# Re-timed slot schedule for the attention tail, with the two shared PSUM banks given new roles

A Trainium2 kernel in raw Bass, reviewed for correctness before it was run.

## The reference

~~~python
import numpy as np
import jax
import jax.numpy as jnp
def _softmax(x, axis=-1):
    return jax.nn.softmax(x, axis=axis)
def _gelu(x):
    return jax.nn.gelu(x, approximate=True)
def _silu(x):
    return jax.nn.silu(x)
def _sigmoid(x):
    return jax.nn.sigmoid(x)
def _layernorm(x, axis=-1, eps=1e-05):
    m = jnp.mean(x, axis=axis, keepdims=True)
    v = jnp.var(x, axis=axis, keepdims=True)
    return (x - m) / jnp.sqrt(v + eps)
def _scatter_add(tgt, idx, src, axis=0):
    return tgt.at[idx].add(src)
def _segment_sum(src, seg, n):
    return jax.ops.segment_sum(src, seg, n)
kernel_name = 'mk_seq_postln_d1_jaxref_r8_546702'
def setup_inputs(seed: int=0):
    np.random.seed(seed)
    _w = jnp.asarray
    def _L0_attn_setup():
        import jax, jax.numpy as jnp
        import numpy as np
        B, T, E, H, W = (2, 256, 128, 16, 128)
        D = E // H
        SCALE = 1.0 / float(np.sqrt(D))
        def _sliding_window_mask(t, window):
            i = jnp.arange(t)[:, None]
            j = jnp.arange(t)[None, :]
            return (j <= i) & (j >= i - window + 1)
        key = jax.random.key(seed)
        k1, k2, k3 = jax.random.split(key, 3)
        x = jax.random.normal(k1, (B, T, E), dtype=jnp.float32)
        w_qkv = jax.random.normal(k2, (3 * E, E), dtype=jnp.float32) * 0.02
        w_out = jax.random.normal(k3, (E, E), dtype=jnp.float32) * 0.02
        return {'x': x, 'w_qkv': w_qkv, 'w_out': w_out}
    _L0_attn_in = _L0_attn_setup()
    def _L0_ffn_setup():
        import jax, jax.numpy as jnp
        import numpy as np
        D, H, E, K = (128, 128, 8, 2)
        def _moe(x, router_w, w_in, b_in, w_out, b_out):
            B, S, Dm = x.shape
            T = B * S
            x2 = x.reshape(T, Dm)
            logits = x2 @ router_w
            probs = jax.nn.softmax(logits, axis=-1)
            top_p, top_e = jax.lax.top_k(probs, K)
            flat_e = top_e.reshape(-1)
            flat_p = top_p.reshape(-1)
            tok = jnp.repeat(jnp.arange(T), K)
            order = jnp.argsort(flat_e)
            se, sp, st = (flat_e[order], flat_p[order], tok[order])
            xd = x2[st]
            N = xd.shape[0]
            h = jnp.zeros((N, H), x.dtype)
            for e in range(E):
                m = (se == e)[:, None]
                h = h + jnp.where(m, jax.nn.gelu(xd @ w_in[e] + b_in[e]), 0.0)
            y = jnp.zeros((N, Dm), x.dtype)
            for e in range(E):
                m = (se == e)[:, None]
                y = y + jnp.where(m, h @ w_out[e] + b_out[e], 0.0)
            y = y * sp[:, None]
            out = jnp.zeros((T, Dm), x.dtype).at[st].add(y)
            return out.reshape(B, S, Dm)
        key = jax.random.key(seed)
        ks = jax.random.split(key, 5)
        s = lambda k, shape, scale: jax.random.normal(k, shape, dtype=jnp.float32) * scale
        return {'input_batch': s(ks[0], (2, 64, D), 1.0), 'router_w': s(ks[1], (D, E), D ** (-0.5)), 'w_in': s(ks[2], (E, D, H), D ** (-0.5)), 'b_in': jnp.zeros((E, H), jnp.float32), 'w_out': s(ks[3], (E, H, D), H ** (-0.5)), 'b_out': jnp.zeros((E, D), jnp.float32)}
    _L0_ffn_in = _L0_ffn_setup()
    _d = {'L0_attn_x': _L0_attn_in['x'], 'L0_attn_w_qkv': _L0_attn_in['w_qkv'], 'L0_attn_w_out': _L0_attn_in['w_out'], 'L0_ffn_router_w': _L0_ffn_in['router_w'], 'L0_ffn_w_in': _L0_ffn_in['w_in'], 'L0_ffn_b_in': _L0_ffn_in['b_in'], 'L0_ffn_w_out': _L0_ffn_in['w_out'], 'L0_ffn_b_out': _L0_ffn_in['b_out']}
    _x0 = _d['L0_attn_x']
    _d['L0_attn_x'] = jax.random.normal(jax.random.fold_in(jax.random.key(seed), 1), (8, 256, 128), dtype=_x0.dtype)
    del _x0
    return _d
def reference(L0_attn_x, L0_attn_w_qkv, L0_attn_w_out, L0_ffn_router_w, L0_ffn_w_in, L0_ffn_b_in, L0_ffn_w_out, L0_ffn_b_out):
    def _L0_attn_ref(x, w_qkv, w_out):
        import jax, jax.numpy as jnp
        import numpy as np
        B, T, E, H, W = (2, 256, 128, 16, 128)
        D = E // H
        SCALE = 1.0 / float(np.sqrt(D))
        def _sliding_window_mask(t, window):
            i = jnp.arange(t)[:, None]
            j = jnp.arange(t)[None, :]
            return (j <= i) & (j >= i - window + 1)
        b, t, e = x.shape
        qkv = x @ w_qkv.T
        q, k, v = jnp.split(qkv, 3, axis=-1)
        def to_heads(a):
            return a.reshape(b, t, H, D).transpose(0, 2, 1, 3)
        q, k, v = (to_heads(q), to_heads(k), to_heads(v))
        att = jnp.einsum('bhqd,bhkd->bhqk', q, k) * jnp.float32(SCALE)
        allowed = _sliding_window_mask(t, W)
        att = jnp.where(allowed[None, None], att, jnp.float32(-jnp.inf))
        att = jax.nn.softmax(att, axis=-1)
        out = jnp.einsum('bhqk,bhkd->bhqd', att, v)
        out = out.transpose(0, 2, 1, 3).reshape(b, t, e)
        return out @ w_out.T
    def _L0_ffn_ref(input_batch, router_w, w_in, b_in, w_out, b_out):
        import jax, jax.numpy as jnp
        import numpy as np
        D, H, E, K = (128, 128, 8, 2)
        def _moe(x, router_w, w_in, b_in, w_out, b_out):
            B, S, Dm = x.shape
            T = B * S
            x2 = x.reshape(T, Dm)
            logits = x2 @ router_w
            probs = jax.nn.softmax(logits, axis=-1)
            top_p, top_e = jax.lax.top_k(probs, K)
            flat_e = top_e.reshape(-1)
            flat_p = top_p.reshape(-1)
            tok = jnp.repeat(jnp.arange(T), K)
            order = jnp.argsort(flat_e)
            se, sp, st = (flat_e[order], flat_p[order], tok[order])
            xd = x2[st]
            N = xd.shape[0]
            h = jnp.zeros((N, H), x.dtype)
            for e in range(E):
                m = (se == e)[:, None]
                h = h + jnp.where(m, jax.nn.gelu(xd @ w_in[e] + b_in[e]), 0.0)
            y = jnp.zeros((N, Dm), x.dtype)
            for e in range(E):
                m = (se == e)[:, None]
                y = y + jnp.where(m, h @ w_out[e] + b_out[e], 0.0)
            y = y * sp[:, None]
            out = jnp.zeros((T, Dm), x.dtype).at[st].add(y)
            return out.reshape(B, S, Dm)
        return _moe(input_batch, router_w, w_in, b_in, w_out, b_out)
    x = L0_attn_x
    x = _layernorm(x + _L0_attn_ref(x, L0_attn_w_qkv, L0_attn_w_out), axis=-1)
    x = _layernorm(x + _L0_ffn_ref(x, L0_ffn_router_w, L0_ffn_w_in, L0_ffn_b_in, L0_ffn_w_out, L0_ffn_b_out), axis=-1)
    return x
_drawn_inputs = setup_inputs
def setup_inputs(seed=0):
    import zlib
    import numpy as np
    out = dict(_drawn_inputs(seed))
    spreads = {'L0_ffn_b_in': (0.0, 0.28), 'L0_ffn_b_out': (0.0, 0.1)}
    factors = {'L0_attn_w_qkv': 4.406, 'L0_attn_w_out': 3.755}
    for name, (base, spread) in spreads.items():
        noise = np.random.default_rng([zlib.crc32(name.encode()), seed]).standard_normal(out[name].shape)
        drawn = base * np.exp(spread * noise) if base else spread * noise
        out[name] = jnp.asarray(drawn.astype(out[name].dtype))
    for name, factor in factors.items():
        out[name] = (out[name] * factor).astype(out[name].dtype)
    return out
~~~

## The kernel before

This version passed the check below.

Parts that the change does not touch are left out, as marked.

~~~python
import concourse.bass as bass
from concourse import mybir
from contextlib import ExitStack
F32 = mybir.dt.float32
F32R = mybir.dt.float32r
BF16 = mybir.dt.bfloat16
ALU = mybir.AluOpType
ACT = mybir.ActivationFunctionType
X_AXIS = mybir.AxisListType.X
P = 128
B = 8
T = 256
E = 128
H = 16
D = E // H
NX = 8
PARTS = 3
PRODUCTS = ((0, 1), (0, 0), (0, 2), (1, 0), (1, 1), (2, 0))
ROWS = len(PRODUCTS) * D
KROWS = ROWS + PARTS
GB = 32
PAIRS = H // 2
QUADS = H // 4
TILES = B * T // P
CH = 512
CT = CH // P
NCH = B * T // CH
VW = 32
SCALE = 1.0 / float(D) ** 0.5
EPS = 1e-5
LOAD_WARM_UP = 8
MASKED = -(2.0 ** 100)
TWO_BF16_ONES = 1.0019378662109375
STACKS = 4
PICKED = 4
TURN_MAX, VALUES, S2, PV = 8, 12, 11, 15
COPY_O, TURN_O, TURN_ATTN, PROJECT_OUT, TURN_X1, LOGITS = 22, 23, 25, 26, 30, 31
PROJECT_QK, STACK = -14, -8
LAST_S1, LAST_S2 = 8 * B - 1, 8 * B - 1 + S2
SCORE_JOBS = {0: (False, 0), 1: (True, 0), 2: (True, 2), 4: (False, 4), 5: (True, 4), 6: (True, 6)}
JOBS = 2 * len(SCORE_JOBS)
FIRST_TWICE = LAST_S1 + 2 - S2 + (LAST_S1 - S2) % 2
def batch_at(slot, offset):
    b, r = divmod(slot - offset, 8)
    return b if r == 0 and 0 <= b < B else None
def pair_at(slot):
    n = slot - S2
    return divmod(n, PAIRS) if 0 <= n < B * PAIRS else None
def quad_at(slot):
    n, r = divmod(slot - PV, 2)
    return divmod(n, QUADS) if r == 0 and 0 <= n < B * QUADS else None
def jobs_at(slot):
    b, r = divmod(slot, 8)
    if b >= B or r not in SCORE_JOBS:
        return None
    second, pair = SCORE_JOBS[r]
    return b, second, pair, b * JOBS + 2 * list(SCORE_JOBS).index(r)
def attention_moe(nc, x_t, x, wqkv_t, wout_t, router_w, w_in, b_in_t, w_out, b_out, out):
    scratch = nc.dram_tensor("scratch", [2, 2, ROWS, 2, PAIRS * T], BF16, kind="Internal").ap()
    with ExitStack() as ctx:
        def sb(name, shape, dt=F32):
            return ctx.enter_context(nc.sbuf_tensor(name, shape, dt))
        def sem(name):
            return ctx.enter_context(nc.semaphore(name))
        score_banks = ctx.enter_context(nc.psum_tensor("score_banks", [P, 3, 512], F32))
        score_bank = [score_banks[:, i, :] for i in range(3)]
        st = ctx.enter_context(nc.psum_tensor("st", [P, 2, 512], F32))
        o_bank = ctx.enter_context(nc.psum_tensor("o_bank", [P, 512], F32))
        misc = [ctx.enter_context(nc.psum_tensor(f"misc{i}", [P, 512], F32)) for i in range(2)]
# ... lines 70 to 170 left out
        def pair_banks(n):
            return score_banks[:, 0:2, :] if n >= FIRST_TWICE and n % 2 == 0 else st
        block = ctx.enter_context(nc.Block())
        EARLY, LATE = slice(0, TILES // 2), slice(TILES // 2, TILES)
        def upper_half(ap):
            return ap.bitcast(BF16)[:, :, :, :, 1::2]
        picked_columns = ident_bf[:, :].rearrange("p (d r n) -> p n r d", d=D, r=2)[:, 0:PICKED, :, :]
        def pick_places(operand, part, a):
            return pick[:, operand, part, :, :].rearrange("p n (r c) -> p n r c", r=2)[:, :, :, a * D:(a + 1) * D]
        def picking_bank(n):
            return (st[:, 0, :], st[:, 1, :], o_bank[:, :])[n % 3]
        def max_stacks_in(b):
            return b // STACKS + (b % STACKS > 0)
        def stacks_in(b):
            return b // STACKS + (b % STACKS > 0)
        def projection_bank(b):
            return misc[1] if b == 1 else misc[0]
        @block.sync
        def _(sp):
            def copies(b, operand, part):
                places = [c for c, product in enumerate(PRODUCTS) if product[operand] == part]
                step = places[1] - places[0]
                at = scratch.offset + ((b % 2 * 2 + operand) * len(PRODUCTS) + places[0]) * E * T
                sp.dma_start(bass.AP(scratch.tensor, at, [[T, P], [step * E * T, len(places)], [1, T]]),
                             parts[b % 2][:, part, operand, :].unsqueeze(1).to_broadcast([P, len(places), T])).then_inc(scratch_written[b % 2], 16)
            def write_parts(b):
                if b >= 2:
                    if b == 2:
                        sp.wait_ge(first_stacked, 64)
                        sp.wait_ge(picked, PICKED)
                    else:
                        sp.wait_ge(stacked[(b - 2) % STACKS], 64 * stacks_in(b - 2))
                sp.wait_ge(part_top, b + 1)
# ... lines 204 to 207 left out
                copies(b, 1, 1)
                sp.wait_ge(part_low, b + 1)
                q_at, k_at = PRODUCTS.index((2, 0)), len(PRODUCTS) + PRODUCTS.index((0, 2))
                at = scratch.offset + (b % 2 * 2 * len(PRODUCTS) + q_at) * E * T
# ... lines 212 to 233 left out
            def stack_max(b):
                sp.wait_ge(max_copied, b + 1)
                for r in range(2):
                    sp.dma_start(qs[b % STACKS][64 * r + ROWS:64 * r + KROWS, :, :],
# ... lines 238 to 243 left out
            for i in range(PARTS):
                sp.dma_start(b_out_rows[i * GB:i * GB + PARTS * NX, :],
                             bass.AP(b_out.tensor, b_out.offset, [[0, PARTS], [E, NX], [1, E]])).then_inc(b_out_loaded, 16)
            write_parts(0)
            write_parts(1)
# ... lines 249 to 254 left out
            for slot in range(LAST_S1 + 2):
# ... lines 256 to 264 left out
                if slot == 10:
                    load_columns(2)
                    sp.dma_start(wout_sb[:, :], wout_t).then_inc(out_w_loaded, 16)
                    sp.dma_start(router_sb[:, :], router_w).then_inc(router_loaded, 16)
                    sp.dma_start(b_in_sb[:, :], b_in_t).then_inc(moe_w_loaded, 16)
                if slot == 25:
# ... lines 271 to 286 left out
        def _(pool):
# ... lines 288 to 361 left out
                                   pattern=[[0, 4], [-1, P]], channel_multiplier=1).then_inc(masked, 1)
            stack_b_out()
            for i in range(2, STACKS):
                pool.memset(ks[i], 1.0).then_inc(ones_late, 1)
            pool.wait_ge(half_ready, 1)
            for slot in range(LAST_S2 + 2):
                n = quad_at(slot + PV - S2 - 2)
                if n is not None:
                    mask_probs(*n)
                b = batch_at(slot, PROJECT_OUT + 1)
                if b is not None:
                    first_deviation(b)
            pool.wait_ge(gate_pad, 1)
            split_gates(0)
            first_deviation(B - 1)
            def second_deviation(c):
                for half in range(2):
                    two = slice(2 * half, 2 * half + 2)
                    pool.wait_ge(moments2_done, c * CT + 2 * half + 2)
# ... lines 381 to 388 left out
        def _(act):
            def exponentials(b, p):
# ... lines 391 to 395 left out
                nc.scalar.activation(probs[g][:, :, two, :].rearrange("p k j c -> p j k c"),
                                     pair_banks(PAIRS * b + p)[:, :, 0:3 * P].rearrange("p j (k c) -> p j k c", k=3), ACT.Exp, scale=SCALE).then_inc(exp_done, 1)
            def take_top(b):
                act.wait_ge(qk_projected, b + 1)
                if b >= 2:
                    act.wait_ge(scratch_written[b % 2], 80 * (b // 2))
                nc.scalar.activation(parts[b % 2][:, 0, :, :], projection_bank(b)[:, :].rearrange("p (a t) -> p a t", a=2), ACT.Copy).then_inc(part_top, 1)
            def take_middle(b):
                act.wait_ge(part_rest, b + 1)
                nc.scalar.activation(parts[b % 2][:, 1, :, :], projection_bank(b)[:, :].rearrange("p (a t) -> p a t", a=2), ACT.Copy).then_inc(part_mid, 1)
            def copy_max(b):
                act.wait_ge(max_turned, b + 1)
                if b == 2:
                    act.wait_ge(st_ready, PAIRS)
                elif b > 2:
                    act.wait_ge(max_stacked[(b - 2) % STACKS], 32 * max_stacks_in(b - 2))
                nc.scalar.activation(max_t[b % 2][:, :], misc[0][:, :].bitcast(BF16)[:, 0:T], ACT.Copy).then_inc(max_copied, 1)
            def pad_v(b):
                act.wait_ge(v_projected, b + 1)
                if b >= 2:
                    act.wait_ge(pv_done, QUADS * (b - 1))
                else:
                    act.wait_ge(v_ones, 8)
                for kt in range(2):
                    for s in range(2):
                        dst = v_sb[b % 2][:, kt, :, (D + 1) * s:(D + 1) * s + D].rearrange("p (t s j) c -> p t s j c", t=2, s=2)[:, :, s, :, :]
                        src = misc[1][:, kt * E:(kt + 1) * E].rearrange("p (t s j c) -> p t s j c", t=2, s=2, j=4)[:, :, s, :, :]
                        nc.scalar.activation(dst, src, ACT.Copy).then_inc(v_padded, 1)
            def copy_output(b):
                act.wait_ge(pv_done, QUADS * (b + 1))
                if b:
                    act.wait_ge(o_turned, b)
                nc.scalar.activation(o_t[:, :, :], o_bank[:, :].rearrange("p (t q) -> p t q", t=2), ACT.Copy).then_inc(o_copied, 1)
            def copy_attention(b):
                act.wait_ge(attn_turned, b + 1)
                if b:
                    act.wait_ge(projected, b)
                nc.scalar.activation(attn_t[:, :], misc[0][:, 0:T], ACT.Copy).then_inc(attn_copied, 1)
            def copy_x1(b):
                act.wait_ge(x1_turned, b + 1)
                if b:
                    act.wait_ge(x1_lo_done, b)
                    act.wait_ge(logits_ready, b)
                nc.scalar.activation(x1_t[:, :], misc[0][:, 0:T], ACT.Copy).then_inc(x1_copied, 1)
            def copy_logits(b):
                act.wait_ge(logits_ready, b + 1)
                nc.scalar.activation(logits[:, 2 * b:2 * b + 2, :],
                                     misc[0][:, 0:2 * NX].rearrange("p (n e) -> p n e", n=2), ACT.Copy).then_inc(logits_copied, 1)
            def route_exponentials(tiles, k):
                act.wait_ge(route_shifted, k)
                nc.scalar.activation(route[1][:, tiles, :], route[0][:, tiles, :], ACT.Exp).then_inc(route_exp, 1)
            def fill_picks():
                act.wait_ge(pick_zeroed, 1)
                act.wait_ge(consts_ready, 2)
                for a, (part, _) in enumerate(PRODUCTS):
                    nc.scalar.activation(pick_places(0, part, a), picked_columns, ACT.Copy).then_inc(picks_ready, 1)
            def take_even(n):
                act.wait_ge(picked, n + 1)
                nc.scalar.activation(stacks[0][0:ROWS, :, n, :], picking_bank(n)[0:ROWS, :].rearrange("p (o t) -> p o t", o=2), ACT.Copy).then_inc(even_stacked, 1)
            fill_picks()
            for b in range(2):
                take_top(b)
                take_middle(b)
            act.wait_ge(ones_ready, 1)
            for n in range(PICKED):
                take_even(n)
            for slot in range(LAST_S2 + 1):
                n = pair_at(slot)
                if n is not None:
                    exponentials(*n)
                for offset, piece in ((TURN_MAX, copy_max), (TURN_ATTN, copy_attention), (PROJECT_QK, take_top), (PROJECT_QK + 1, take_middle),
                                      (VALUES, pad_v), (COPY_O, copy_output), (TURN_X1, copy_x1), (LOGITS, copy_logits)):
                    b = batch_at(slot, offset)
                    if b is not None:
                        piece(b)
                if slot == LAST_S1 + 3:
                    route_exponentials(EARLY, 1)
            def gelu(c, e):
                n = c * NX + e
                act.wait_ge(hid_ready, n + 1)
                if n >= 2:
# ... lines 477 to 479 left out
            def copy_gates(c):
                act.wait_ge(gate_turned, c + 1)
                if c:
                    act.wait_ge(bias_ready, c)
                nc.scalar.activation(gate_t[:, :], gate_bank[0:PARTS * GB, :].bitcast(BF16)[:, 0:CH], ACT.Copy).then_inc(gate_copied, 1)
            def second_norm(c, n):
                if n == 0:
                    act.wait_ge(shift2_ready, c + 1)
                if n % 2 == 0 and c:
                    act.wait_ge(stored[n // 2], c * 16)
                nc.scalar.activation(y_sb[:, n, :], x1[:, c * CT + n, :], ACT.Identity, bias=shift2[:, n:n + 1], scale=rstd2[:, n:n + 1]).then_inc(y_normed, 1)
            gelu(0, 0)
            gelu(0, 1)
# ... lines 493 to 523 left out
        def _(dve):
# ... lines 525 to 532 left out
            def route_shift(tiles, last):
                wide = row_stat[0][:, tiles].unsqueeze(2).to_broadcast([P, TILES // 2, NX])
                dve.wait_ge(logits_copied, last + 1)
                link(nc.vector.tensor_reduce(row_stat[0][:, tiles], logits[:, tiles, :], X_AXIS, ALU.max))
                nc.vector.tensor_tensor(route[0][:, tiles, :], logits[:, tiles, :], wide, ALU.subtract).then_inc(route_shifted, 1)
            def choose(tiles, k, stage, meanwhile=None):
# ... lines 539 to 559 left out
                if stage == 3:
                    link(nc.vector.tensor_tensor(second, second, first, ALU.add), meanwhile)
                    nc.vector.tensor_tensor(gate[:, tiles, :], second, prob, ALU.mult).then_inc(gate_done, 1)
                    dve.wait_ge(gate_done, k)
            def take_low(b):
                p = parts[b % 2]
                dve.wait_ge(part_mid, b + 1)
                nc.vector.tensor_tensor(p[:, 2, :, :], projection_bank(b)[:, :].rearrange("p (a t) -> p a t", a=2), p[:, 1, :, :],
                                        ALU.subtract).then_inc(part_low, 1)
            def take_maxima(b, second, pair, job):
                top = max_parts[b % 2][:, :, :, 0, :]
                if job % JOBS == 0 and b >= 2:
                    dve.wait_ge(max_turned, b - 1)
                for r in range(2):
                    dve.wait_ge(scores_ready, job + r + 1)
                    bank = score_bank[(job + r) % 3]
                    if second:
                        nc.vector.tensor_reduce(top[:, 1, r, pair:pair + 2], bank[:, 0:384].rearrange("p (h c) -> p h c", h=2),
                                                X_AXIS, ALU.max, negate=True).then_inc(maxima, 1)
                    else:
                        nc.vector.tensor_reduce(top[:, 0, r, pair:pair + 4], bank[:, :].rearrange("p (h c) -> p h c", h=4),
                                                X_AXIS, ALU.max, negate=True).then_inc(maxima, 1)
            def split_max(b):
                part = max_parts[b % 2]
                upper = upper_half(part[:, :, :, :, :])
                dve.wait_ge(maxima, JOBS * (b + 1))
                nc.vector.tensor_tensor(part[:, :, :, 1, :], part[:, :, :, 0, :], upper[:, :, :, 0, :], ALU.subtract).then_inc(max_rested, 1)
                dve.wait_ge(max_rested, b + 1)
                nc.vector.tensor_tensor(part[:, :, :, 2, :], part[:, :, :, 1, :], upper[:, :, :, 1, :], ALU.subtract).then_inc(max_split, 1)
            def normalise(b):
                turned = misc[1][:, :].rearrange("p (n t j c) -> p n t j c", n=2, t=2, j=4)
                dve.wait_ge(o_turned, b + 1)
                if b:
                    dve.wait_ge(attn_turned, b)
                for n in range(2):
                    nc.vector.reciprocal(inv_sum[:, n, :].rearrange("p (t s j) -> p t j s", t=2, s=2),
                                         turned[:, n, :, :, D:2 * (D + 1):D + 1]).then_inc(sums_inverted, 1)
                dve.wait_ge(sums_inverted, 2 * b + 2)
                for n in range(2):
                    for t in range(2):
                        src = turned[:, n, t, :, 0:2 * (D + 1)].rearrange("p j (s c) -> p s j c", s=2)[:, :, :, 0:D]
                        inv = inv_sum[:, n, t * H // 2:(t + 1) * H // 2].rearrange("p (s j) -> p s j", s=2).unsqueeze(3).to_broadcast([P, 2, 4, D])
                        dst = attn[:, n, t * 64:(t + 1) * 64].rearrange("p (s j c) -> p s j c", s=2, j=4)
                        nc.vector.tensor_tensor(dst, src, inv, ALU.mult).then_inc(normed, 1)
            def first_residual(b):
                dve.wait_ge(projected, b + 1)
                dve.wait_ge(x_loaded[b // 2], 16)
                if b:
                    dve.wait_ge(x1_done, 2 * b)
                nc.vector.tensor_tensor(resid[:, :, :], misc[1][:, 0:T].rearrange("p (n e) -> p n e", n=2),
                                        x_sb[:, 2 * b:2 * b + 2, :], ALU.add).then_inc(resid_done, 1)
            def first_stats(b):
                dve.wait_ge(resid_done, b + 1)
                for n in range(2):
                    nc.vector.bn_stats(stats[:, n, :], resid[:, n, :]).then_inc(stats_done, 1)
            def first_moments(b):
                dve.wait_ge(stats_done, 2 * b + 2)
                for n in range(2):
                    nc.vector.bn_aggr(moments[:, n, :], stats[:, n, :]).then_inc(moments_done, 1)
            def first_norm(b):
                dve.wait_ge(rstd_done, b + 1)
                for n in range(2):
                    nc.vector.tensor_scalar(x1[:, 2 * b + n, :], resid[:, n, :], moments[:, n, 0:1], rstd[:, n:n + 1],
                                            ALU.subtract, ALU.mult).then_inc(x1_done, 1)
            def split_x1(b):
                cols = slice(b * T, (b + 1) * T)
                dve.wait_ge(x1_copied, b + 1)
                nc.vector.tensor_copy(x1_hi[:, cols], x1_t[:, :]).then_inc(x1_hi_done, 1)
                dve.wait_ge(x1_hi_done, b + 1)
                nc.vector.tensor_tensor(x1_lo[:, cols], x1_t[:, :], x1_hi[:, cols].bitcast(F32), ALU.subtract).then_inc(x1_lo_done, 1)
            def split_weights():
                dve.wait_ge(moe_w_loaded, 16 * 3)
# ... lines 632 to 654 left out
            fill_picks()
            for room in max_room:
                nc.vector.memset(room[:, :, :, :], 0.0).then_inc(max_room_zeroed, 1)
            dve.wait_ge(max_room_zeroed, 2)
            take_low(0)
            take_low(1)
            for n in range(PICKED):
                take_odd(n)
            for slot in range(LAST_S2 + 1):
                b = batch_at(slot, TURN_O + 1)
                if b is not None:
                    normalise(b)
                b = batch_at(slot, PROJECT_OUT + 1)
                if b is not None:
                    first_stats(b)
                    first_moments(b)
                b = batch_at(slot, TURN_X1 - 1)
                if b is not None:
                    first_norm(b)
                n = jobs_at(slot)
                if n is not None:
                    take_maxima(*n)
                b = batch_at(slot, TURN_MAX - 1)
                if b is not None:
                    split_max(b)
                b = batch_at(slot, PROJECT_OUT)
                if b is not None:
                    first_residual(b)
                b = batch_at(slot, PROJECT_QK + 2)
                if b is not None:
                    take_low(b)
                b = batch_at(slot, TURN_X1 + 1)
                if b is not None:
                    split_x1(b)
                if slot == LAST_S1 + 2:
                    split_weights()
                if slot == LAST_S1 + 1:
                    route_shift(EARLY, B // 2 - 1)
                if slot > LAST_S1 + 3 and slot <= LAST_S1 + 7:
                    choose(EARLY, 1, slot - LAST_S1 - 4)
            def token_rows(c, n):
                return x1[:, c * CT + n, :]
            def add_share(c, e, n):
                nc.vector.scalar_tensor_tensor(token_rows(c, n), y_bank[e % 4][:, n * E:(n + 1) * E], gate[:, c * CT + n, e:e + 1],
                                               token_rows(c, n), ALU.mult, ALU.add).then_inc(y_added, 1)
            def add_tile(c, e, n):
                if n == 0:
                    dve.wait_ge(y_ready, c * NX + e + 1)
                if e == NX - 2:
                    if n == 0:
                        dve.wait_ge(bias_added, c + 1)
                elif e:
                    dve.wait_ge(y_added, c * (NX * CT) + (e - 1) * CT + n + 1)
                add_share(c, e, n)
# ... lines 709 to 722 left out
            def add_bias(c):
                dve.wait_ge(bias_ready, c + 1)
                dve.wait_ge(y_added, c * (NX * CT) + (NX - 2) * CT)
                rows = x1[:, c * CT:(c + 1) * CT, :]
                nc.vector.tensor_tensor(rows, bias_bank[:, :].rearrange("p (n e) -> p n e", n=CT), rows, ALU.add).then_inc(bias_added, 1)
            def second_stats(c, half):
# ... lines 729 to 735 left out
            def second_norm(c, half):
                dve.wait_ge(rstd2_done, c * 2 + half + 1)
                dve.wait_ge(stored[half], c * 16)
                for n in (2 * half, 2 * half + 1):
                    nc.vector.tensor_scalar(y_sb[:, n, :], token_rows(c, n), moments2[:, n, 0:1], rstd2[:, n:n + 1],
                                            ALU.subtract, ALU.mult).then_inc(y_normed, 1)
            def second_shift(c):
                dve.wait_ge(rstd2_done, c * 2 + 2)
                nc.vector.scalar_tensor_tensor(shift2[:, :], moments2[:, :, 0], -1.0, rstd2[:, :], ALU.mult, ALU.mult).then_inc(shift2_ready, 1)
            first_stats(B - 2)
            first_moments(B - 2)
            first_norm(B - 2)
            add_expert(0, 0)
            split_x1(B - 2)
            add_expert(0, 1)
            normalise(B - 1)
            add_expert(0, 2)
            add_expert(0, 3)
            first_residual(B - 1)
            first_stats(B - 1)
            first_moments(B - 1)
            add_expert(0, 4)
            first_norm(B - 1)
# ... lines 759 to 763 left out
            second_shift(0)
            split_x1(B - 1)
            add_expert(1, 1)
            route_shift(LATE, B - 1)
# ... lines 768 to 788 left out
            second_norm(NCH - 1, 1)
        @block.tensor
        def _(pe):
            mm = nc.tensor.matmul
            def keep_warm(count, bank=o_bank[:, :]):
                for _ in range(count):
                    mm(bank, idle_rows[:, 0:P], idle_rows[:, :], start=True, stop=True)
            def project_qk(b):
                bank = projection_bank(b)
                for a in range(2):
                    last = mm(bank[:, a * T:(a + 1) * T], wqkv_sb[:, a * E:(a + 1) * E], x_t_sb[:, b * T:(b + 1) * T],
                              start=a == 0, stop=a == 1, skip_group_check=True)
                last.then_inc(qk_projected, 1)
            def subtract_top(b):
                pe.wait_ge(part_top, b + 1)
                mm(projection_bank(b)[:, :], minus_bf[:, :], parts[b % 2][:, 0, :, :], start=False, stop=True, skip_group_check=True).then_inc(part_rest, 1)
            def project_v(b):
                if b == 1:
                    pe.wait_ge(v_padded, 4)
                elif b:
                    pe.wait_ge(resid_done, b - 1)
                for kt in range(2):
                    at = b * T + kt * P
                    last = mm(misc[1][:, kt * E:(kt + 1) * E], x_t_sb[:, at:at + P], wqkv_sb[:, 2 * E:3 * E], start=True, stop=True)
                last.then_inc(v_projected, 1)
            def scores(b, second, pair, job):
                q, k = qs[b % STACKS], ks[b % STACKS]
                heads, width = (2, 192) if second else (4, P)
                if job == 0:
                    pe.wait_ge(even_stacked, PICKED)
# ... lines 819 to 854 left out
            def turned_scores(b, p):
                q, k = qs[b % STACKS], ks[b % STACKS]
                if b == 0 and p == 0:
                    pe.wait_ge(max_copied, 1)
                    pe.wait_ge(max_picks, 3)
                elif p == 0:
# ... lines 861 to 882 left out
            def weigh_values(b, g):
                t, s = g // 2, g % 2
                pe.wait_ge(masked, 2 * (QUADS * b + g) + 2)
                if g == 0:
                    pe.wait_ge(v_padded, 4 * b + 4)
                    if b:
                        pe.wait_ge(o_copied, b)
                for kt in range(2):
                    for j in range(4):
                        v = v_sb[b % 2][:, kt, 4 * g + j, :]
                        rows = slice(VW * j, VW * (j + 1))
                        if kt == 0:
                            last = mm(o_bank[rows, t * T:(t + 1) * T], v, probs[g][:, 0:2, j, :], start=s == 0, stop=s == 1, skip_group_check=True)
                        else:
                            last = mm(o_bank[rows, t * T + P:(t + 1) * T], v, probs[g][:, 2, j, :], start=False, stop=s == 1, skip_group_check=True)
                last.then_inc(pv_done, 1)
            def pick_pair(n):
                if n >= 3:
                    pe.wait_ge(even_stacked, n - 2)
                    pe.wait_ge(odd_stacked, n - 2)
                for operand in range(2):
                    for part in range(PARTS):
                        last = mm(picking_bank(n)[:, operand * T:(operand + 1) * T], pick[:, operand, part, n, :], parts[0][:, part, operand, :],
                                  start=operand + part == 0, stop=part == PARTS - 1, skip_group_check=True)
                last.then_inc(picked, 1)
            def turn_max(b):
                turned = misc[0][:, :].bitcast(BF16)
                if b >= 3:
                    pe.wait_ge(logits_copied, b - 2)
                elif b:
                    pe.wait_ge(part_low, b + 2)
                pe.wait_ge(max_split, b + 1)
                for n in range(2):
                    upper = max_room[b % 2][:, n, :, :].rearrange("p r c -> p (r c)").bitcast(BF16)[:, 1::2]
                    last = nc.tensor.transpose(turned[:, n * P:(n + 1) * P], upper, ident_bf[:, :])
                last.then_inc(max_turned, 1)
            def turn_output(b):
                if b + 1 < B:
                    pe.wait_ge(v_padded, 4 * b + 8)
                else:
                    pe.wait_ge(resid_done, b)
                pe.wait_ge(o_copied, b + 1)
                for n in range(2):
                    for t in range(2):
                        last = nc.tensor.transpose(misc[1][:, (2 * n + t) * P:(2 * n + t + 1) * P], o_t[:, t, n * P:(n + 1) * P], ident[:, :])
                last.then_inc(o_turned, 1)
            def turn_attention(b):
                if b + 2 < B:
                    pe.wait_ge(max_copied, b + 3)
                else:
                    pe.wait_ge(logits_copied, b)
                pe.wait_ge(normed, 4 * b + 4)
                for n in range(2):
                    last = nc.tensor.transpose(misc[0][:, n * P:(n + 1) * P], attn[:, n, :], ident[:, :])
                last.then_inc(attn_turned, 1)
            def project_out(b):
                pe.wait_ge(attn_copied, b + 1)
                for n in range(2):
                    last = mm(misc[1][:, n * E:(n + 1) * E], attn_t[:, n * P:(n + 1) * P], wout_sb[:, :], start=True, stop=True)
                last.then_inc(projected, 1)
            def turn_x1(b):
                if b + 5 < B:
                    pe.wait_ge(part_low, b + 6)
                pe.wait_ge(x1_done, 2 * b + 2)
                for n in range(2):
                    last = nc.tensor.transpose(misc[0][:, n * P:(n + 1) * P], x1[:, 2 * b + n, :], ident[:, :])
                last.then_inc(x1_turned, 1)
            def route_logits(b):
                pe.wait_ge(x1_copied, b + 1)
                for n in range(2):
                    last = mm(misc[0][:, n * NX:(n + 1) * NX], x1_t[:, n * P:(n + 1) * P], router_sb[:, :], start=True, stop=True)
                last.then_inc(logits_ready, 1)
            def first_layer(c, e):
                n = c * NX + e
                if n == 1:
                    pe.wait_ge(exp_done, B * PAIRS - 1)
                if n >= 2:
                    pe.wait_ge(gelu_done, n - 1)
                cols = slice(c * CH, (c + 1) * CH)
                for i, (w, xx) in enumerate(((w_in_lo, x1_hi), (w_in_hi, x1_lo), (w_in_hi, x1_hi))):
                    last = mm(hid_bank[e % 2], w[:, e, :], xx[:, cols], start=i == 0, stop=i == 2)
                last.then_inc(hid_ready, 1)
            def second_layer(c, e):
# ... lines 966 to 998 left out
            for b in range(2):
                pe.wait_ge(x_t_loaded[b], 16)
                project_qk(b)
                subtract_top(b)
            pe.wait_ge(picks_ready, 2 * len(PRODUCTS))
            pe.wait_ge(part_low, 1)
            for n in range(PICKED):
                pick_pair(n)
            pe.wait_ge(consts_ready, 7)
            for slot in range(LAST_S2 + 1):
                n = pair_at(slot)
                if n is not None:
                    turned_scores(*n)
                elif 0 < slot < S2:
                    keep_warm(2)
                b = batch_at(slot, TURN_MAX)
                if b is not None:
                    turn_max(b)
                b = batch_at(slot, TURN_ATTN)
                if b is not None:
                    if b == 0:
                        pe.wait_ge(out_w_loaded, 16)
                    turn_attention(b)
                b = batch_at(slot, PROJECT_OUT)
                if b is not None:
                    project_out(b)
                b = batch_at(slot, PROJECT_QK)
                if b is not None:
                    if b % 2 == 0:
                        pe.wait_ge(x_t_loaded[1 + b // 2], 16)
                    if b == 2:
                        pe.wait_ge(part_low, 2)
                    elif b < 5:
                        pe.wait_ge(max_copied, b - 2)
                    else:
                        pe.wait_ge(attn_copied, b - 4)
                    project_qk(b)
                b = batch_at(slot, VALUES)
                if b is not None:
                    project_v(b)
                b = batch_at(slot, TURN_X1)
                if b is not None:
                    turn_x1(b)
                b = batch_at(slot, TURN_O)
                if b is not None:
                    turn_output(b)
                b = batch_at(slot, LOGITS)
                if b is not None:
                    if b == 0:
                        pe.wait_ge(router_loaded, 16)
                    route_logits(b)
                n = quad_at(slot)
                if n is not None:
                    weigh_values(*n)
                b = batch_at(slot, PROJECT_QK + 1)
                if b is not None:
                    subtract_top(b)
                n = jobs_at(slot)
                if n is not None:
                    scores(*n)
                if slot > LAST_S1 + 1 and slot < LAST_S2 - 1:
                    keep_warm(2, hid_bank[0])
                if slot == LAST_S2 - 1:
                    pe.wait_ge(w_lo_done, 1)
                    first_layer(0, 0)
            weigh_values(B - 1, QUADS - 2)
            first_layer(0, 1)
            second_layer(0, 0)
            weigh_values(B - 1, QUADS - 1)
# ... lines 1068 to 1070 left out
            route_logits(B - 2)
            turn_output(B - 1)
            unit(0, 4)
            turn_attention(B - 1)
            unit(0, 5)
            project_out(B - 1)
            unit(0, 6)
            turn_gates(0)
            first_layer(0, 7)
            pe.wait_ge(resid_done, B)
            biases(0)
            second_layer(0, 6)
# ... lines 1083 to 1088 left out
            for e in range(2, NX):
                unit(1, e)
                if e == 4:
                    pe.wait_ge(logits_copied, B)
                    turn_gates(1)
                if e == 6:
# ... lines 1095 to 1105 left out
_OUT = (B, T, E)
def kernel(L0_attn_x, L0_attn_w_qkv, L0_attn_w_out, L0_ffn_router_w, L0_ffn_w_in, L0_ffn_b_in, L0_ffn_w_out, L0_ffn_b_out):
# ... lines 1108 to 1130 left out
    args = [nc.dram_tensor(name, a.shape, F32, kind="ExternalInput").ap() for name, a in arrays.items()]
    args.append(nc.dram_tensor("out", (B * T, E), F32, kind="ExternalOutput").ap())
# ... lines 1133 to 1136 left out
~~~

## The change

The change shortens the software pipeline from the attention output to the router. The output transpose moves to misc[0], while the attention transpose, the x1 transpose and the logits move to misc[1], so each bank carries one short chain per eight slots. Slot offsets are tightened, scores are issued first in each slot, and the waits that guard the two banks are rewritten for the new order. The split of x1 into high and low parts gets its own late offset, SPLIT_X1, and the hand-written tails after the loops are adjusted to match.

~~~diff
--- before.py
+++ after.py
@@ -32,11 +32,11 @@
 MASKED = -(2.0 ** 100)
 TWO_BF16_ONES = 1.0019378662109375
 STACKS = 4
 PICKED = 4
-TURN_MAX, VALUES, S2, PV = 8, 12, 11, 15
-COPY_O, TURN_O, TURN_ATTN, PROJECT_OUT, TURN_X1, LOGITS = 22, 23, 25, 26, 30, 31
-PROJECT_QK, STACK = -14, -8
+TURN_MAX, VALUES, S2, PV = 8, 10, 11, 15
+COPY_O, TURN_O, TURN_ATTN, PROJECT_OUT, TURN_X1, LOGITS, SPLIT_X1 = 21, 22, 23, 24, 28, 30, 34
+PROJECT_QK, SUBTRACT, STACK = -14, -12, -8
 LAST_S1, LAST_S2 = 8 * B - 1, 8 * B - 1 + S2
 SCORE_JOBS = {0: (False, 0), 1: (True, 0), 2: (True, 2), 4: (False, 4), 5: (True, 4), 6: (True, 6)}
 JOBS = 2 * len(SCORE_JOBS)
 FIRST_TWICE = LAST_S1 + 2 - S2 + (LAST_S1 - S2) % 2
@@ -182,8 +182,10 @@
         def max_stacks_in(b):
             return b // STACKS + (b % STACKS > 0)
         def stacks_in(b):
             return b // STACKS + (b % STACKS > 0)
+        def x1_bank(b):
+            return misc[1] if b + 1 < B else misc[0]
         def projection_bank(b):
             return misc[1] if b == 1 else misc[0]
         @block.sync
         def _(sp):
@@ -367,9 +369,9 @@
             for slot in range(LAST_S2 + 2):
                 n = quad_at(slot + PV - S2 - 2)
                 if n is not None:
                     mask_probs(*n)
-                b = batch_at(slot, PROJECT_OUT + 1)
+                b = batch_at(slot, PROJECT_OUT + 2)
                 if b is not None:
                     first_deviation(b)
             pool.wait_ge(gate_pad, 1)
             split_gates(0)
@@ -429,19 +431,19 @@
             def copy_attention(b):
                 act.wait_ge(attn_turned, b + 1)
                 if b:
                     act.wait_ge(projected, b)
-                nc.scalar.activation(attn_t[:, :], misc[0][:, 0:T], ACT.Copy).then_inc(attn_copied, 1)
+                nc.scalar.activation(attn_t[:, :], misc[1][:, 0:T], ACT.Copy).then_inc(attn_copied, 1)
             def copy_x1(b):
                 act.wait_ge(x1_turned, b + 1)
                 if b:
                     act.wait_ge(x1_lo_done, b)
                     act.wait_ge(logits_ready, b)
-                nc.scalar.activation(x1_t[:, :], misc[0][:, 0:T], ACT.Copy).then_inc(x1_copied, 1)
+                nc.scalar.activation(x1_t[:, :], x1_bank(b)[:, 0:T], ACT.Copy).then_inc(x1_copied, 1)
             def copy_logits(b):
                 act.wait_ge(logits_ready, b + 1)
                 nc.scalar.activation(logits[:, 2 * b:2 * b + 2, :],
-                                     misc[0][:, 0:2 * NX].rearrange("p (n e) -> p n e", n=2), ACT.Copy).then_inc(logits_copied, 1)
+                                     x1_bank(b)[:, 0:2 * NX].rearrange("p (n e) -> p n e", n=2), ACT.Copy).then_inc(logits_copied, 1)
             def route_exponentials(tiles, k):
                 act.wait_ge(route_shifted, k)
                 nc.scalar.activation(route[1][:, tiles, :], route[0][:, tiles, :], ACT.Exp).then_inc(route_exp, 1)
             def fill_picks():
@@ -462,10 +464,10 @@
             for slot in range(LAST_S2 + 1):
                 n = pair_at(slot)
                 if n is not None:
                     exponentials(*n)
-                for offset, piece in ((TURN_MAX, copy_max), (TURN_ATTN, copy_attention), (PROJECT_QK, take_top), (PROJECT_QK + 1, take_middle),
-                                      (VALUES, pad_v), (COPY_O, copy_output), (TURN_X1, copy_x1), (LOGITS, copy_logits)):
+                for offset, piece in ((TURN_MAX, copy_max), (PROJECT_QK, take_top), (VALUES + 1, pad_v), (SUBTRACT, take_middle),
+                                      (TURN_X1 + 1, copy_x1), (COPY_O, copy_output), (LOGITS, copy_logits), (TURN_ATTN, copy_attention)):
                     b = batch_at(slot, offset)
                     if b is not None:
                         piece(b)
                 if slot == LAST_S1 + 3:
@@ -586,9 +588,9 @@
                 nc.vector.tensor_tensor(part[:, :, :, 1, :], part[:, :, :, 0, :], upper[:, :, :, 0, :], ALU.subtract).then_inc(max_rested, 1)
                 dve.wait_ge(max_rested, b + 1)
                 nc.vector.tensor_tensor(part[:, :, :, 2, :], part[:, :, :, 1, :], upper[:, :, :, 1, :], ALU.subtract).then_inc(max_split, 1)
             def normalise(b):
-                turned = misc[1][:, :].rearrange("p (n t j c) -> p n t j c", n=2, t=2, j=4)
+                turned = misc[0][:, :].rearrange("p (n t j c) -> p n t j c", n=2, t=2, j=4)
                 dve.wait_ge(o_turned, b + 1)
                 if b:
                     dve.wait_ge(attn_turned, b)
                 for n in range(2):
@@ -660,33 +662,33 @@
             take_low(1)
             for n in range(PICKED):
                 take_odd(n)
             for slot in range(LAST_S2 + 1):
-                b = batch_at(slot, TURN_O + 1)
+                b = batch_at(slot, SPLIT_X1)
+                if b is not None:
+                    split_x1(b)
+                n = jobs_at(slot)
+                if n is not None:
+                    take_maxima(*n)
+                b = batch_at(slot, SUBTRACT + 1)
+                if b is not None:
+                    take_low(b)
+                b = batch_at(slot, TURN_O)
                 if b is not None:
                     normalise(b)
+                b = batch_at(slot, TURN_MAX - 1)
+                if b is not None:
+                    split_max(b)
+                b = batch_at(slot, PROJECT_OUT)
+                if b is not None:
+                    first_residual(b)
                 b = batch_at(slot, PROJECT_OUT + 1)
                 if b is not None:
                     first_stats(b)
                     first_moments(b)
                 b = batch_at(slot, TURN_X1 - 1)
                 if b is not None:
                     first_norm(b)
-                n = jobs_at(slot)
-                if n is not None:
-                    take_maxima(*n)
-                b = batch_at(slot, TURN_MAX - 1)
-                if b is not None:
-                    split_max(b)
-                b = batch_at(slot, PROJECT_OUT)
-                if b is not None:
-                    first_residual(b)
-                b = batch_at(slot, PROJECT_QK + 2)
-                if b is not None:
-                    take_low(b)
-                b = batch_at(slot, TURN_X1 + 1)
-                if b is not None:
-                    split_x1(b)
                 if slot == LAST_S1 + 2:
                     split_weights()
                 if slot == LAST_S1 + 1:
                     route_shift(EARLY, B // 2 - 1)
@@ -741,10 +743,9 @@
                                             ALU.subtract, ALU.mult).then_inc(y_normed, 1)
             def second_shift(c):
                 dve.wait_ge(rstd2_done, c * 2 + 2)
                 nc.vector.scalar_tensor_tensor(shift2[:, :], moments2[:, :, 0], -1.0, rstd2[:, :], ALU.mult, ALU.mult).then_inc(shift2_ready, 1)
-            first_stats(B - 2)
-            first_moments(B - 2)
+            split_x1(B - 3)
             first_norm(B - 2)
             add_expert(0, 0)
             split_x1(B - 2)
             add_expert(0, 1)
@@ -802,11 +803,13 @@
             def subtract_top(b):
                 pe.wait_ge(part_top, b + 1)
                 mm(projection_bank(b)[:, :], minus_bf[:, :], parts[b % 2][:, 0, :, :], start=False, stop=True, skip_group_check=True).then_inc(part_rest, 1)
             def project_v(b):
-                if b == 1:
+                if b == 0:
+                    pe.wait_ge(part_low, 2)
+                elif b == 1:
                     pe.wait_ge(v_padded, 4)
-                elif b:
+                else:
                     pe.wait_ge(resid_done, b - 1)
                 for kt in range(2):
                     at = b * T + kt * P
                     last = mm(misc[1][:, kt * E:(kt + 1) * E], x_t_sb[:, at:at + P], wqkv_sb[:, 2 * E:3 * E], start=True, stop=True)
@@ -906,52 +909,52 @@
                                   start=operand + part == 0, stop=part == PARTS - 1, skip_group_check=True)
                 last.then_inc(picked, 1)
             def turn_max(b):
                 turned = misc[0][:, :].bitcast(BF16)
-                if b >= 3:
-                    pe.wait_ge(logits_copied, b - 2)
-                elif b:
-                    pe.wait_ge(part_low, b + 2)
+                if b >= 2:
+                    pe.wait_ge(normed, 4 * b - 4)
+                else:
+                    pe.wait_ge(part_low, b + 3)
                 pe.wait_ge(max_split, b + 1)
                 for n in range(2):
                     upper = max_room[b % 2][:, n, :, :].rearrange("p r c -> p (r c)").bitcast(BF16)[:, 1::2]
                     last = nc.tensor.transpose(turned[:, n * P:(n + 1) * P], upper, ident_bf[:, :])
                 last.then_inc(max_turned, 1)
             def turn_output(b):
-                if b + 1 < B:
-                    pe.wait_ge(v_padded, 4 * b + 8)
-                else:
-                    pe.wait_ge(resid_done, b)
+                if b + 4 < B:
+                    pe.wait_ge(part_low, b + 5)
+                elif b + 1 < B:
+                    pe.wait_ge(max_copied, b + 2)
                 pe.wait_ge(o_copied, b + 1)
                 for n in range(2):
                     for t in range(2):
-                        last = nc.tensor.transpose(misc[1][:, (2 * n + t) * P:(2 * n + t + 1) * P], o_t[:, t, n * P:(n + 1) * P], ident[:, :])
+                        last = nc.tensor.transpose(misc[0][:, (2 * n + t) * P:(2 * n + t + 1) * P], o_t[:, t, n * P:(n + 1) * P], ident[:, :])
                 last.then_inc(o_turned, 1)
             def turn_attention(b):
-                if b + 2 < B:
-                    pe.wait_ge(max_copied, b + 3)
+                if b:
+                    pe.wait_ge(logits_copied, b)
                 else:
-                    pe.wait_ge(logits_copied, b)
+                    pe.wait_ge(v_padded, 8)
                 pe.wait_ge(normed, 4 * b + 4)
                 for n in range(2):
-                    last = nc.tensor.transpose(misc[0][:, n * P:(n + 1) * P], attn[:, n, :], ident[:, :])
+                    last = nc.tensor.transpose(misc[1][:, n * P:(n + 1) * P], attn[:, n, :], ident[:, :])
                 last.then_inc(attn_turned, 1)
             def project_out(b):
                 pe.wait_ge(attn_copied, b + 1)
                 for n in range(2):
                     last = mm(misc[1][:, n * E:(n + 1) * E], attn_t[:, n * P:(n + 1) * P], wout_sb[:, :], start=True, stop=True)
                 last.then_inc(projected, 1)
             def turn_x1(b):
-                if b + 5 < B:
-                    pe.wait_ge(part_low, b + 6)
+                if b + 2 < B:
+                    pe.wait_ge(v_padded, 4 * b + 12)
                 pe.wait_ge(x1_done, 2 * b + 2)
                 for n in range(2):
-                    last = nc.tensor.transpose(misc[0][:, n * P:(n + 1) * P], x1[:, 2 * b + n, :], ident[:, :])
+                    last = nc.tensor.transpose(x1_bank(b)[:, n * P:(n + 1) * P], x1[:, 2 * b + n, :], ident[:, :])
                 last.then_inc(x1_turned, 1)
             def route_logits(b):
                 pe.wait_ge(x1_copied, b + 1)
                 for n in range(2):
-                    last = mm(misc[0][:, n * NX:(n + 1) * NX], x1_t[:, n * P:(n + 1) * P], router_sb[:, :], start=True, stop=True)
+                    last = mm(x1_bank(b)[:, n * NX:(n + 1) * NX], x1_t[:, n * P:(n + 1) * P], router_sb[:, :], start=True, stop=True)
                 last.then_inc(logits_ready, 1)
             def first_layer(c, e):
                 n = c * NX + e
                 if n == 1:
@@ -1005,21 +1008,19 @@
             for n in range(PICKED):
                 pick_pair(n)
             pe.wait_ge(consts_ready, 7)
             for slot in range(LAST_S2 + 1):
+                n = jobs_at(slot)
+                if n is not None:
+                    scores(*n)
                 n = pair_at(slot)
                 if n is not None:
                     turned_scores(*n)
                 elif 0 < slot < S2:
                     keep_warm(2)
                 b = batch_at(slot, TURN_MAX)
                 if b is not None:
                     turn_max(b)
-                b = batch_at(slot, TURN_ATTN)
-                if b is not None:
-                    if b == 0:
-                        pe.wait_ge(out_w_loaded, 16)
-                    turn_attention(b)
                 b = batch_at(slot, PROJECT_OUT)
                 if b is not None:
                     project_out(b)
                 b = batch_at(slot, PROJECT_QK)
@@ -1027,36 +1028,36 @@
                     if b % 2 == 0:
                         pe.wait_ge(x_t_loaded[1 + b // 2], 16)
                     if b == 2:
                         pe.wait_ge(part_low, 2)
-                    elif b < 5:
+                    else:
                         pe.wait_ge(max_copied, b - 2)
-                    else:
-                        pe.wait_ge(attn_copied, b - 4)
                     project_qk(b)
                 b = batch_at(slot, VALUES)
                 if b is not None:
                     project_v(b)
+                b = batch_at(slot, SUBTRACT)
+                if b is not None:
+                    subtract_top(b)
                 b = batch_at(slot, TURN_X1)
                 if b is not None:
                     turn_x1(b)
-                b = batch_at(slot, TURN_O)
-                if b is not None:
-                    turn_output(b)
                 b = batch_at(slot, LOGITS)
                 if b is not None:
                     if b == 0:
                         pe.wait_ge(router_loaded, 16)
                     route_logits(b)
+                b = batch_at(slot, TURN_O)
+                if b is not None:
+                    turn_output(b)
                 n = quad_at(slot)
                 if n is not None:
                     weigh_values(*n)
-                b = batch_at(slot, PROJECT_QK + 1)
-                if b is not None:
-                    subtract_top(b)
-                n = jobs_at(slot)
-                if n is not None:
-                    scores(*n)
+                b = batch_at(slot, TURN_ATTN)
+                if b is not None:
+                    if b == 0:
+                        pe.wait_ge(out_w_loaded, 16)
+                    turn_attention(b)
                 if slot > LAST_S1 + 1 and slot < LAST_S2 - 1:
                     keep_warm(2, hid_bank[0])
                 if slot == LAST_S2 - 1:
                     pe.wait_ge(w_lo_done, 1)
~~~

## The check

The check is the build for the chip, then a run in the instruction-level simulator with its race detector on. The run must end, and the outputs must be finite and agree with the reference within bounds. The ways it can end:

A. it passes
B. a data race: two accesses to the same memory (SBUF, PSUM or DRAM) that nothing orders, a PSUM bank conflict among them
C. a semaphore race: a wait that different increments can meet, or an increment or clear that is not ordered with a wait and can change what the wait sees
D. deadlock or hang: instructions wait on each other for ever, whether the build finds the cycle, the simulator stops, or the run times out
E. NaN or inf turns up in an output or on the way
F. wrong values: finite, but they differ from the reference by more than the check allows
G. a read of memory that was never written or still holds another tile's data, or an access out of bounds
H. the build refuses the kernel: no space, an operand or instruction that the hardware rules do not allow, or a check of the builder such as low-precision accumulation
I. the chip stops the program with an error

## The review, before the run

Constants: B = 8, LAST_S1 = 63, LAST_S2 = 74. The PE, ACT and DVE loops run slots 0 to 74.

**misc[0], window k.** The order is turn_max(k-1) at 8k, project_qk(k+2) at 8k+2, subtract_top(k+2) at 8k+4, turn_output(k-2) at 8k+6.
- project_qk waits `max_copied, b - 2`, which is copy_max(k-1). Safe.
- turn_output waits `part_low, b + 5`, which is take_low(k+2). For b = 4 to 6 it waits `max_copied, b + 2`. Safe.
- turn_output(7) has no bank wait, but turn_attention(6) already waited for normalise(6) on PE. Safe.
- turn_max waits `normed, 4 * b - 4`, which is normalise(b-2). For b = 0 and 1 it waits part_low 3 and 4. Safe.

**misc[1], window k.** The order is project_out(k-3), project_v(k-1), turn_x1(k-3), logits(k-3), turn_attention(k-2).
- The guards are `resid_done, b - 1`, `v_padded, 4 * b + 12`, `x1_copied`, `logits_copied, b` and `attn_copied`. Each names the previous reader.
- Start cases: project_v(0) waits for part_low 2, and turn_attention(0) for v_padded 8. Safe.
- Batch 7's x1 goes to misc[0], apparently because `pe.wait_ge(resid_done, B)` before `biases(0)` marks misc[1] as taken.

**Deadlock.** Each wait traced points to an earlier slot or to an earlier step of the same slot. For batch b:
- copy_output 8b+21, turn_output and normalise 8b+22, turn_attention 8b+23, project_out 8b+24;
- moments 8b+25, deviation 8b+26, norm 8b+27, turn_x1 8b+28, copy_x1 8b+29.

Moving scores first needs the previous slot's maxima, which DVE takes before its other work except split_x1. No cycle found.

**Loop against tail, batch by batch.**
- normalise and first_residual: batch 6 at 70 and 72, batch 7 in the tail. Right.
- first_stats and first_moments: batch 6 now at 73, and their tail calls are removed. Right.
- first_norm: batch 6 would be slot 75, so the tail keeps it. Right.
- Pool first_deviation: batch 6 at 74, inside its range of 76. Right.
- split_x1: `batch_at(74, 34)` gives divmod(40, 8) = (5, 0), so batch 5 runs in the loop's last slot. The tail then calls `split_x1(B - 3)`, which is batch 5 again.

**What the repeat does.** After the loop x1_hi_done and x1_lo_done are both 6.
- The second split_x1(5) issues its tensor_copy into x1_hi, which will make x1_hi_done 7.
- It then waits `dve.wait_ge(x1_hi_done, b + 1)`, which is 6 and already met. The subtract reads `x1_hi[:, cols]` with nothing ordering it after the copy just issued.
- The shift persists. split_x1(6) waits for 7, already given by the repeat, while its own copy gives 8. split_x1(7) waits for 8 while its own copy gives 9. All three subtracts lose their guard.

Sharing an engine does not close this. The Trainium skill's VectorE page says the drain between DVE operations does not make a same-engine read-after-write safe and that a semaphore does. The kernel follows that rule with max_rested, sums_inverted, stats_done and `link`.

x1_lo_done is also one ahead, so copy_x1(7)'s `x1_lo_done, 7` no longer proves split_x1(6) finished. That reuse of x1_t is still ordered through first_norm(7), x1_done and turn_x1(7).

All increments of these semaphores come from DVE in program order, and every wait is a "greater or equal". The surplus therefore gives neither a semaphore race nor a hang. The repeated batch would recompute identical values, so a wrong number is less likely than a race report.

**Shapes, dtypes, numerics.** Only bank handles and order change. Views and access widths stay the same.

**Least trusted place:** `split_x1(B - 3)` after the DVE loop.

Chances: A 7%, B 82%, C 4%, D 3%, E 1%, F 1%, G 1%, H 1%, I 0%.

Forecast: B.

## The result

The version failed with a data race.

~~~text
RaceCondition: Single-core race (core 0)
WRITE(x1_hi) without proper synchronization with prior op READ(x1_hi) which is DVE instruction #260, but this WRITE is only synchronized with DVE instructions through #259.
Prior Instruction I-1492 : DVE TensorTensor wait:S[x1_hi_done]>=6 out=[dt.float32r@x1_lo_set+1280:[[2048, 128], [1, 256]]] in=[dt.float32@x1_t_set:[[256, 128], [1, 256]], dt.float32@x1_hi_set+1280:[[2048, 128], [1, 256]]] op=AluOpType.subtract  update:S[x1_lo_done]++1
Current Instruction I-1494 : DVE TensorCopy wait:S[x1_copied]>=6 out=[dt.float32r@x1_hi_set+1280:[[2048, 128], [1, 256]]] in=[dt.float32@x1_t_set:[[256, 128], [1, 256]]]  update:S[x1_hi_done]++1
~~~

## The repair

A later version passed the same check. Against the failing version:

~~~diff
--- before.py
+++ after.py
@@ -738,19 +738,18 @@
             def second_norm(c, half):
                 dve.wait_ge(rstd2_done, c * 2 + half + 1)
                 dve.wait_ge(stored[half], c * 16)
                 for n in (2 * half, 2 * half + 1):
                     nc.vector.tensor_scalar(y_sb[:, n, :], token_rows(c, n), moments2[:, n, 0:1], rstd2[:, n:n + 1],
                                             ALU.subtract, ALU.mult).then_inc(y_normed, 1)
             def second_shift(c):
                 dve.wait_ge(rstd2_done, c * 2 + 2)
                 nc.vector.scalar_tensor_tensor(shift2[:, :], moments2[:, :, 0], -1.0, rstd2[:, :], ALU.mult, ALU.mult).then_inc(shift2_ready, 1)
-            split_x1(B - 3)
             first_norm(B - 2)
             add_expert(0, 0)
             split_x1(B - 2)
             add_expert(0, 1)
             normalise(B - 1)
             add_expert(0, 2)
             add_expert(0, 3)
             first_residual(B - 1)
             first_stats(B - 1)
~~~

## Why

**The fault.** Batch 5 is split twice, once by the DVE slot loop and once by the code after it.

The change gives the split its own offset, `SPLIT_X1` = 34, and issues it in the loop with `b = batch_at(slot, SPLIT_X1)`. The loop is `for slot in range(LAST_S2 + 1)` with LAST_S2 = 74, so slot 74 is its last trip. There 74 - 34 = 40, and divmod(40, 8) = (5, 0), so the loop runs `split_x1(5)` in its final slot. The code after the loop then begins with `split_x1(B - 3)`, and B - 3 = 5.

Before the change the split was at TURN_X1 + 1 = 31. Batch 5 fell at slot 71 and batch 6 at slot 79, outside the loop, so the tail rightly began with batch 6.

**How the message arises.** `split_x1` has two instructions per batch:
- a `tensor_copy` from x1_t into x1_hi, which waits only on `x1_copied, b + 1`;
- a subtract into x1_lo that reads x1_hi, which waits on `x1_hi_done, b + 1`.

Both instructions in the message belong to batch 5. Their x1_hi offset is 1280 = 5 × 256, and their waits are `x1_hi_done` >= 6 and `x1_copied` >= 6. I-1492 is the subtract of the loop's call. I-1494 is the copy of the tail's call, since only one subtract for that batch can come before a copy for it.

No other branch of slot 74 matches a batch on DVE, so the repeated copy is the next Vector operation after that subtract. Its `x1_copied` >= 6 was already met for the first call and says nothing of the subtract. No wait on `x1_lo_done` stands between them. The copy therefore overwrites x1_hi columns that the subtract may still be reading, a write after a read.

The message says DVE is synchronized "only" through #259, one before the subtract. That fits the subtract's own wait having covered the first copy. The numbering of that copy is not shown.

**What else follows by count (not run).** The repeat raises `x1_hi_done` to 7 and `x1_lo_done` to 7. `split_x1(6)` then waits for 7 and `split_x1(7)` for 8, each met before its own copy finishes, so their subtracts also lose their order after the copy.

**The repair.** It deletes `split_x1(B - 3)` and nothing else. Each column range of x1_hi is again written once, and both counters again equal the number of batches split. The waits of batches 6 and 7 regain their meaning. This is a cure: the duplicate work is gone, not merely ordered.

The new bank roles, the rewritten PE waits, the moved scores and the other offsets play no part, since the passing version keeps them all. SPLIT_X1 = 34 is half of the conflict, but it is harmless once the tail call is gone.

**Not settled.** The tool printed one race. Whether it would also have reported the later subtracts, whether any output would have differed, and whether waits in the lines left out relied on the shifted counts are not shown.

## On a chip

The reported pair would probably do no harm, because by the code the repeated copy writes the same bytes that the first subtract reads. The shifted counts could do harm: for batches 6 and 7 the subtract follows its copy with a wait already met, and the Trainium skill's VectorE page says the drain between operations does not make a same-engine read-after-write safe. The copy it measured read the tail just written, while this subtract reads all 256 columns from the first, so the page does not show that x1_lo would come out wrong; no chip run is shown.

## The review in hindsight

The review chose the right letter and found the right line. The deciding step was "`batch_at(74, 34)` gives divmod(40, 8) = (5, 0)", set against the tail's `split_x1(B - 3)`. Checking each piece's last loop slot against the hand-written tail, batch by batch, brought it out.

One flaw is real. The review described the race as the repeated subtract reading x1_hi unordered after the repeated copy. The tool stopped one instruction earlier, at that copy against the first call's subtract.

The step that passed it by was "The second split_x1(5) issues its tensor_copy into x1_hi, which will make x1_hi_done 7." It took the write for granted and did not ask who last read those columns. The copy's only wait, `dve.wait_ge(x1_copied, b + 1)`, shows that nothing covers the earlier reader.

The review's claim that the guards of batches 6 and 7 are lost agrees with the counts, but no run shows it.

## What to carry to other kernels

When a slot offset or loop bound changes in a software pipeline with a hand-written tail, compute for each piece the last batch the loop issues and compare it with the first batch in the tail. Each batch must occur exactly once. A repeated call is not harmless because it recomputes the same values: it can overwrite bytes with readers still in flight, and it pushes counting semaphores ahead, so later waits can be met too early. For each repeated write, look for a wait on the last reader, even on the same engine.
